# A change to a kernel

A Trainium2 kernel in Tile. Each change is traced through the code before it is run; then its result is given, and at the end why.

## The inputs

From the reference program:

~~~python
kernel_name = 'mk_adj_preln_d2_adj_256_8f8e17'
def setup_inputs(seed: int = 0):
    np.random.seed(seed)
    _w = jnp.asarray
    def _rec_inputs():
        import jax
        import jax.numpy as jnp
        _gk = jax.random.key(seed)
        x = -0.0005207 + 1.001 * jax.random.normal(jax.random.fold_in(_gk, 1), (8, 2048, 256), jnp.float32)
        _w = (1.0 + jnp.arange(2048, dtype=jnp.float32)) ** -0.5
        _w = _w / _w.mean()
        _pij = jnp.clip(0.0078125 * _w[:, None] * _w[None, :], 0.0, 1.0)
        _a = jax.random.uniform(jax.random.fold_in(_gk, 2), (2048, 2048)) < _pij
        adj = _a.astype(jnp.int32)
        return x, adj
    x, adj = _rec_inputs()
    def _L0_gnn_setup():
        import jax, jax.numpy as jnp
        import numpy as np
        import math
        CHUNK = 256
        NUM_HEADS = 4
        EPS = 1e-05
        key = jax.random.key(seed)
        ks = jax.random.split(key, 12)
        B, N, F = (4, 2048, 256)
        x = jax.random.normal(ks[0], (B, N, F), dtype=jnp.float32)
        adj_matrix = jax.random.randint(ks[1], (N, N), 0, 2, dtype=jnp.int32)
        s = 1.0 / math.sqrt(F)
        Wq = jax.random.normal(ks[2], (F, F), dtype=jnp.float32) * s
        bq = jnp.zeros((F,), dtype=jnp.float32)
        Wk = jax.random.normal(ks[3], (F, F), dtype=jnp.float32) * s
        bk = jnp.zeros((F,), dtype=jnp.float32)
        Wv = jax.random.normal(ks[4], (F, F), dtype=jnp.float32) * s
        bv = jnp.zeros((F,), dtype=jnp.float32)
        Wo = jax.random.normal(ks[5], (F, F), dtype=jnp.float32) * s
        bo = jnp.zeros((F,), dtype=jnp.float32)
        gamma = jnp.ones((F,), dtype=jnp.float32)
        beta = jnp.zeros((F,), dtype=jnp.float32)
        return {'x': x, 'adj_matrix': adj_matrix, 'Wq': Wq, 'bq': bq, 'Wk': Wk, 'bk': bk, 'Wv': Wv, 'bv': bv, 'Wo': Wo, 'bo': bo, 'gamma': gamma, 'beta': beta}
    _L0_gnn_all = _L0_gnn_setup()
    _L0_gnn_in = {k: v for k, v in _L0_gnn_all.items() if k in ('Wq', 'bq', 'Wk', 'bk', 'Wv', 'bv', 'Wo', 'bo', 'gamma', 'beta', )}
    del _L0_gnn_all
    def _L1_gnn_setup():
        import jax, jax.numpy as jnp
        import numpy as np
        IN_F = 256
        OUT_F = 256
        ALPHA = 0.01
        NEG_INF = -1000000000.0
        key = jax.random.key(seed)
        k_inp, k_adj, k_W, k_a = jax.random.split(key, 4)
        inp = jax.random.normal(k_inp, (8, 2048, IN_F), dtype=jnp.float32)
        adj = jax.random.randint(k_adj, (2048, 2048), 0, 2, dtype=jnp.int32)
        gain = 1.414
        lim_W = gain * np.sqrt(6.0 / (IN_F + OUT_F))
        W = jax.random.uniform(k_W, (IN_F, OUT_F), minval=-lim_W, maxval=lim_W, dtype=jnp.float32)
        lim_a = gain * np.sqrt(6.0 / (2 * OUT_F + 1))
        a = jax.random.uniform(k_a, (2 * OUT_F, 1), minval=-lim_a, maxval=lim_a, dtype=jnp.float32)
        return {'inp': inp, 'adj': adj, 'W': W, 'a': a}
    _L1_gnn_all = _L1_gnn_setup()
    _L1_gnn_in = {k: v for k, v in _L1_gnn_all.items() if k in ('W', 'a', )}
    del _L1_gnn_all
    return {
        "x": x,
        "adj": adj,
        "L0_gnn_Wq": _L0_gnn_in["Wq"],
        "L0_gnn_bq": _L0_gnn_in["bq"],
        "L0_gnn_Wk": _L0_gnn_in["Wk"],
        "L0_gnn_bk": _L0_gnn_in["bk"],
        "L0_gnn_Wv": _L0_gnn_in["Wv"],
        "L0_gnn_bv": _L0_gnn_in["bv"],
        "L0_gnn_Wo": _L0_gnn_in["Wo"],
        "L0_gnn_bo": _L0_gnn_in["bo"],
        "L0_gnn_gamma": _L0_gnn_in["gamma"],
        "L0_gnn_beta": _L0_gnn_in["beta"],
        "L1_gnn_W": _L1_gnn_in["W"],
        "L1_gnn_a": _L1_gnn_in["a"],
    }
~~~

## The kernel

This version passes the check below. Parts that the changes do not touch are left out, as marked.

~~~python
from contextlib import ExitStack
import concourse.bass as bass
import concourse.tile as tile
from concourse import mybir
from concourse.masks import make_identity
from concourse._compat import with_exitstack
F32 = mybir.dt.float32
BF16 = mybir.dt.bfloat16
I32 = mybir.dt.int32
I8 = mybir.dt.int8
AF = mybir.ActivationFunctionType
ALU = mybir.AluOpType
AX = mybir.AxisListType
PSUM = bass.MemoryType.PSUM
P = 128
# ... lines 16 to 22 left out
def gnn_two_layers(
# ... lines 24 to 35 left out
    gamma: bass.AP,
    beta: bass.AP,
# ... lines 38 to 40 left out
):
    nc = tc.nc
    B, N, F = x.shape
    FC = F // P
    DH = F // HEADS
    Q = P // 4
    NP = HEADS // 2
    NT = N // P
    NB = 512
    TB = NB // P
    NNB = N // NB
# ... lines 52 to 54 left out
    assert F == 256 and DH == 64 and N % NB == 0 and KT == 2
    const = ctx.enter_context(tc.tile_pool(name="const", bufs=1))
    xpool = ctx.enter_context(tc.tile_pool(name="xpool", bufs=2))
    small = ctx.enter_context(tc.tile_pool(name="small", bufs=4))
    ps = ctx.enter_context(tc.tile_pool(name="ps", bufs=2, space=PSUM))
    def ps_s():
        return ps.tile([P, 2, 512], F32, tag="s", name="ps_s")
    def ps_n():
        return ps.tile([P, 512], F32, tag="n", name="ps_n")
    def ps_t():
        return ps.tile([P, 512], F32, tag="t", name="ps_t")
    turn_about = [False, 0]
    def ps_m():
        if turn_about[0]:
            turn_about[1] += 1
# ... lines 70 to 81 stand in the diff
    make_identity(nc, ident)
    ident_b = const.tile([P, P], BF16, name="ident_b")
    nc.vector.tensor_copy(ident_b, ident)
    eps = const.tile([P, 1], F32, name="eps")
    nc.gpsimd.memset(eps, EPS)
    negshift = const.tile([P, 1], F32, name="negshift")
    nc.gpsimd.memset(negshift, -SHIFT)
    ones = const.tile([P, Q], F32, name="ones")
    nc.gpsimd.memset(ones, 1.0)
    wqT = const.tile([P, FC, F], F32, name="wqT")
    wkT = const.tile([P, FC, F], F32, name="wkT")
    wvT = const.tile([P, FC, F], F32, name="wvT")
    woT = const.tile([P, FC, F], F32, name="woT")
    w1s = const.tile([P, FC, F + 2], F32, name="w1s")
    kept = ctx.enter_context(tc.tile_pool(name="kept", bufs=1, space=bass.MemoryType.DRAM))
    bound_d = [kept.tile([P, NT, NB], I8, name=f"bound_d{nb}") for nb in range(NNB)]
    bounds, bounds1 = {}, {}
# ... lines 99 to 104 left out
    def store_bounds(nb):
        nc.sync.dma_start(bound_d[nb], bounds[nb])
    lone = const.tile([P, NT], F32, name="lone")
    missing = const.tile([P, NT, 2], F32, name="missing")
    g = const.tile([P, NT, F + 1], F32, name="g")
    nc.gpsimd.memset(g[:, :, F:F + 1], 1.0)
    def row(src):
        return bass.AP(tensor=src.tensor, offset=src.offset, ap=[[0, P], [1, F]])
    def row_bcast(src, name):
        t = const.tile([P, F], F32, name=name)
        nc.sync.dma_start(t, row(src))
        return t
    def column(src, name):
        t = const.tile([P, FC], F32, name=name)
        nc.sync.dma_start(t, src.rearrange("(c p) -> p c", p=P))
        return t
    def load_x(b, nb, tag, bufs):
        t = xpool.tile([P, TB, F], F32, tag=tag, name=tag, bufs=bufs)
        nc.sync.dma_start(t, x[b, nb * NB:(nb + 1) * NB, :].rearrange("(t p) f -> p t f", p=P))
        return t
    def hn_tile(name="hn"):
        return work.tile([P, 2, F], F32, tag="hn", name=name, bufs=5)
    def first(piece):
        piece.kind = "first"
        return piece
    def pe(piece):
        piece.kind = "pe"
        return piece
# ... lines 133 to 136 left out
    def load_output_weight(w):
        raw = hn_tile("raw")
        for c in range(FC):
# ... lines 140 to 145 left out
    def turn_weight(raw, wT):
        pt = ps_m()
        for di in range(FC):
            for do in range(FC):
                k = di * FC + do
                nc.tensor.transpose(pt[:, k * P:(k + 1) * P], raw[:, do, di * P:(di + 1) * P], ident)
        nc.vector.tensor_copy(wT.rearrange("p c f -> p (c f)"), pt)
    HALF = N // 2
    def load_rows(t, half):
        rows = xpool.tile([P, HALF], I32, tag="x", name="rows", bufs=NNB)
        nc.sync.dma_start(rows, adj[t * P:(t + 1) * P, half * HALF:(half + 1) * HALF])
        return rows
    def missing_of(rows, t, half):
        z = work.tile([P, HALF], BF16, tag="hn", name="z", bufs=5)
        nc.vector.tensor_scalar(
            z, rows, 0.0, 0.0, op0=ALU.is_equal, op1=ALU.add, accum_out=missing[:, t, half:half + 1]
        )
        return z
    def turn_missing(z):
        pt = ps.tile([P, 8, P], BF16, tag="t", name="ps_z")
        for k in range(8):
            nc.tensor.transpose(pt[:, k, :], z[:, k * P:(k + 1) * P], ident_b)
        return pt
    def keep_bounds(pt, t, half):
        nc.scalar.activation(
            bounds[t // TB][:, half * 8:(half + 1) * 8, (t % TB) * P:(t % TB + 1) * P], pt, AF.Copy,
            scale=-2.0 * CLIP * SC, bias=CLIP * SC,
        )
    def find_lone():
        nc.vector.tensor_reduce(lone, missing, AX.X, ALU.add)
        nc.vector.tensor_scalar(lone, lone, float(N), None, op0=ALU.is_equal)
    def adjacency(nb):
        got = {}
        parts = [(nb * TB + i, half) for i in range(TB) for half in range(2)]
        def load(i):
            got[i] = load_rows(*parts[i])
        def find(i):
            got[i] = missing_of(got[i], *parts[i])
        def turn(i):
            got[i] = turn_missing(got[i])
        def keep(i):
# ... lines 187 to 198 stand in the diff
        return todo
    def norm_stats(t4, mv, tiles):
        for t in tiles:
            stats = small.tile([P, 6], F32, tag="stats", name="stats")
            nc.vector.bn_stats(stats, t4[:, t, :])
            nc.vector.bn_aggr(mv[:, t, :], stats)
    def norm_power(mv, rn):
        nc.scalar.activation(rn[:, 0, :], mv[:, :, 1], AF.Ln, bias=eps)
        nc.scalar.activation(rn[:, 0, :], rn[:, 0, :], AF.Exp, scale=-0.5)
    def norm_shift(mv, rn):
        nc.vector.scalar_tensor_tensor(
            rn[:, 1, :], mv[:, :, 0], -1.0, rn[:, 0, :], op0=ALU.mult, op1=ALU.mult
        )
    def norm_tiles(tag, bufs):
        mv = small.tile([P, TB, 2], F32, tag="mv", name="mv")
        rn = small.tile([P, 2, TB], F32, tag=tag, name=tag, bufs=bufs)
        return mv, rn
    def normed(t4, rn, t2):
        hn = hn_tile()
        for i in range(2):
            t = 2 * t2 + i
            nc.scalar.activation(
                hn[:, i, :], t4[:, t, :], AF.Relu, bias=rn[:, 1, t:t + 1], scale=rn[:, 0, t:t + 1]
            )
        return hn
    def transposed(hns, c):
        pt = ps_m()
        for t in range(TB):
            nc.tensor.transpose(pt[:, t * P:(t + 1) * P], hns[t // 2][:, t % 2, c * P:(c + 1) * P], ident)
        return pt
    class Projection:
# ... lines 230 to 236 stand in the diff
            if tiles[0] == 0:
                self.mv[nb], self.rn[nb] = norm_tiles("krn", 2 * NNB)
            norm_stats(self.x[nb], self.mv[nb], tiles)
        def power(self, nb):
            norm_power(self.mv[nb], self.rn[nb])
        def shift(self, nb):
            norm_shift(self.mv[nb], self.rn[nb])
        def norm(self, nb, t2):
            self.hns.setdefault(nb, []).append(normed(self.x[nb], self.rn[nb], t2))
        def turn(self, nb, c):
            self.put(nb, c)
            self.take(nb, c)
# ... lines 249 to 260 stand in the diff
        def qk(self, nb, part=None, bank=ps_m):
            cols = slice(nb * NB, (nb + 1) * NB)
            for i, (w, b_c, dst) in enumerate(((wqT, bq_c, self.q), (wkT, bk_c, self.k))):
                for do in range(FC) if part in (None, i) else ():
                    pp = bank()
                    for di in range(FC):
                        nc.tensor.matmul(
                            pp, w[:, di, do * P:(do + 1) * P], self.hT[nb][:, di, :],
                            start=di == 0, stop=di == FC - 1,
                        )
                    nc.scalar.activation(dst[do][:, cols], pp, AF.Identity, bias=b_c[:, do:do + 1])
        def values(self, nb):
            if self.v is None:
                self.v = work.tile([P, NT, F], F32, tag="v", name="v", bufs=1)
            for t2 in range(TB // 2):
                pp = ps_m()
                for i in range(2):
                    t = 2 * t2 + i
                    for di in range(FC):
                        nc.tensor.matmul(
                            pp[:, i * F:(i + 1) * F], self.hT[nb][:, di, t * P:(t + 1) * P], wvT[:, di, :],
                            start=di == 0, stop=di == FC - 1,
                        )
                t0 = nb * TB + 2 * t2
                nc.vector.tensor_tensor(
                    self.v[:, t0:t0 + 2, :], pp.rearrange("p (i f) -> p i f", i=2),
                    bv_r[:, None, :].to_broadcast([P, 2, F]), op=ALU.add,
                )
    SYNC = mybir.DependencyInfo(mybir.DependencyClass.Sync, mybir.DependencyReason.DATA)
    def fence(before, after):
        nop = nc.sync.nop()
        for x in before:
            tc.add_manual_dep(nop.ins, x.ins.name, SYNC, reason="both write one bank of PSUM")
        for x in after:
            tc.add_manual_dep(x.ins, nop.ins.name, SYNC, reason="both write one bank of PSUM")
    class Attention:
        STEPS = [(nb, j) for nb in range(NNB) for j in range(NCH)]
        ORDER = [(0, 1), (0, 0), (1, 1), (1, 0)]
        def __init__(self, proj):
            self.q, self.k, self.v = proj.q, proj.k, proj.v
            self.before, self.rest = {}, ()
            self.s, self.e, self.both, self.num, self.total, self.rz, self.prod, self.ctxT = ({} for _ in range(8))
        def logits(self, n, o, kt):
            nb, j = self.STEPS[n]
            p, i = self.ORDER[o]
            rows = slice(i * DH, (i + 1) * DH)
            if kt == 0:
                self.s[n, o] = ps_s()
# ... lines 309 to 314 left out
        def values(self, n, half, c, kt):
            nb, j = self.STEPS[n]
            rows = slice(half * DH, (half + 1) * DH)
            started = (n, c) in self.num
            if not started:
                self.num[n, c] = ps_n()
            made = []
            for h in range(HEADS):
                p, i = divmod(h, 2)
                at = h * DH + c * Q
                made.append(nc.tensor.matmul(
                    self.num[n, c][h * Q:(h + 1) * Q, :], self.v[rows, j * KT + kt, at:at + Q],
                    self.e[n, p][rows, i * KT + kt, :],
                    start=not started, stop=half == (1 if c else 0) and kt == KT - 1,
                ))
            return made
        def sums(self, n, half):
# ... lines 332 to 354 left out
        def add(self, n, p):
            self.both[n, p] = work.tile([P, 2, NB], F32, tag="both", name="both")
            e = self.e[n, p].rearrange("p (i k) q -> p k i q", k=KT)
            nc.gpsimd.tensor_tensor(self.both[n, p], e[:, 0], e[:, 1], op=ALU.add)
# ... lines 359 to 377 left out
        def begin(self, f, pieces=()):
            self.run(pieces, "first")
            if self.has(f - 3):
                made = {}
                for kt in range(KT):
                    for half, c in ((0, 0), (1, 1)):
                        made.setdefault(c, []).extend(self.values(f - 3, half, c, kt))
                for c in range(2):
                    fence(self.before.pop((f - 3, c)), made[c])
            if self.has(f - 1):
                self.clip(f - 1, 0)
            if self.has(f - 3):
                self.invert(f - 3)
            if self.has(f - 2):
                self.exponentials(f - 2, 3)
            if self.has(f - 1):
                self.exponentials(f - 1, 0)
            self.run(pieces, "pe")
            if self.has(f - 1):
                for kt in range(KT):
                    self.logits(f - 1, 1, kt)
                    self.logits(f - 1, 2, kt)
            if self.has(f - 3):
                self.scale(f - 3, 0)
                self.scale(f - 3, 1)
            if self.has(f - 2):
                self.add(f - 2, 1)
            if self.has(f - 3):
                self.gather(f - 3)
            self.rest = pieces
        def end(self, f, pieces=()):
# ... lines 409 to 416 left out
            if self.has(f - 2):
                made = {}
                for kt in range(KT):
                    for half, c in ((0, 1), (1, 0)):
                        made.setdefault(c, []).extend(self.values(f - 2, half, c, kt))
# ... lines 422 to 425 left out
            if self.has(f - 2):
                sums = self.sums(f - 2, 1)
# ... lines 428 to 431 left out
            self.run(pieces, None)
            self.run(pieces, "pe")
            if self.has(f - 2):
                fence(sums, self.sums(f - 2, 0))
            if self.has(f):
                self.logits(f, 0, 1)
            if self.has(f - 1):
                self.clip(f - 1, 3)
                self.add(f - 1, 0)
        @staticmethod
        def run(pieces, kind):
            for piece in pieces:
                if getattr(piece, "kind", None) == kind:
                    piece()
    class Between:
        def __init__(self, nb, proj, attention, sd, sums):
            self.nb, self.proj, self.attention, self.sd, self.sums = nb, proj, attention, sd, sums
            self.hn0, self.pp, self.hns = {}, {}, []
        def load(self):
            self.x4 = load_x(self.proj.b, self.nb, "x", NNB)
        def residual(self, t2):
            self.hn0[t2] = normed(self.x4, self.proj.rn[self.nb], t2)
        def output(self, t2):
            ctxT = self.attention.ctxT[self.nb]
            pp = self.pp[t2] = ps_m()
            for i in range(2):
                t = 2 * t2 + i
                for c in range(FC):
                    nc.tensor.matmul(
                        pp[:, i * F:(i + 1) * F], ctxT[:, c, t * P:(t + 1) * P], woT[:, c, :],
                        start=c == 0, stop=c == FC - 1,
                    )
        def take(self, t2):
            if t2 == 0:
                self.o4 = work.tile([P, TB, F], F32, tag="o4", name="o4", bufs=1)
                self.mv, self.rn = norm_tiles("rn", 4)
            nc.vector.tensor_tensor(
                self.o4[:, 2 * t2:2 * t2 + 2, :], self.pp[t2].rearrange("p (i f) -> p i f", i=2),
                self.hn0[t2], op=ALU.add,
            )
        def bias(self, t2):
            hn = self.hn0[t2]
            nc.vector.tensor_tensor(hn, hn, bo_r[:, None, :].to_broadcast([P, 2, F]), op=ALU.add)
        def stats(self, tiles):
            norm_stats(self.o4, self.mv, tiles)
        def power(self):
            norm_power(self.mv, self.rn)
        def shift(self):
            norm_shift(self.mv, self.rn)
        def scaled(self, tiles):
            for t in tiles:
                o = self.o4[:, t, :]
# ... lines 484 to 499 stand in the diff
            norm_stats(self.x4, self.mv1, tiles)
        def power1(self):
            norm_power(self.mv1, self.rn1)
        def shift1(self):
            norm_shift(self.mv1, self.rn1)
# ... lines 505 to 516 stand in the diff
            for di in range(FC):
                nc.tensor.matmul(
                    pp[:, 0:F + 2], self.hT[:, di, t * P:(t + 1) * P], w1s[:, di, :],
                    start=di == 0, stop=di == FC - 1,
                )
        def keep(self, t):
            pp = self.pp[t]
# ... lines 524 to 564 stand in the diff
            self.b, self.blocks, self.sd, self.sums = b, blocks, sd, sums
            self.src = {}
            self.cd = small.tile([P, 2, NT], F32, tag="cd", name="cd", bufs=2)
        def mean(self):
            hsum = self.hsum
            pm = ps_m()[:, 0:F]
            for c in range(FC):
                nc.tensor.matmul(
                    pm, hsum[:, c:c + 1].to_broadcast([P, P]), w1s[:, c, 0:F], start=c == 0, stop=c == FC - 1
                )
            self.average = work.tile([P, F], F32, tag="mean", name="mean", bufs=1)
            nc.scalar.activation(self.average, pm, AF.Relu, scale=1.0 / N)
        def total(self):
            hsum = self.hsum = small.tile([P, FC], F32, tag="hsum", name="hsum", bufs=1)
            nc.vector.tensor_reduce(hsum, self.sums.rearrange("p n c -> p c n"), AX.X, ALU.add)
        def targets(self, t0=0, t1=NT):
            d = self.sd[:, 1, t0:t1]
            nc.scalar.activation(self.cd[:, 0, t0:t1], d, AF.Exp)
            nc.scalar.activation(self.cd[:, 1, t0:t1], d, AF.Exp, scale=SLOPE, bias=negshift)
        def sources(self, nb):
            pt = ps_m() if nb < 2 or nb % 2 else ps_s()[:, 0, :]
            for i in range(TB):
                t = TB * nb + i
                nc.tensor.transpose(
                    pt[:, i * P:(i + 1) * P], self.sd[:, 0, t:t + 1].to_broadcast([P, P]), ident
                )
            self.src[nb] = work.tile([P, NB], F32, tag="hn", name="src", bufs=5)
            nc.scalar.activation(self.src[nb], pt, AF.Exp, scale=1.0 - SLOPE, bias=negshift)
        def weights(self, nb, j4):
            w = work.tile([P, 4, NB], F32, tag="e", name="w", bufs=5)
            for i in range(4):
                j = 4 * j4 + i
                nc.vector.tensor_scalar(
                    w[:, i, :], self.src[nb], self.cd[:, 0, j:j + 1], self.cd[:, 1, j:j + 1],
                    op0=ALU.mult, op1=ALU.max,
                )
                if i % 2:
                    two = w[:, i - 1:i + 1, :]
                    nc.vector.scalar_tensor_tensor(
                        two, bounds1[nb][:, j - 1:j + 1, :], 0.0, two, op0=ALU.is_gt, op1=ALU.mult
                    )
            return w
        def accumulators(self, nb):
            if nb % 2 == 0:
                return [a[:, i, :] for a in (ps_s(), ps_s()) for i in range(2)]
            return [ps_n(), ps_t(), ps_n(), ps_t()]
        def products(self, accs, w, j4):
            pairs = [(i, t) for i in range(4) for t in range(TB)]
            if 4 * j4 + 4 == NT:
                pairs = [(i, t) for t in range(TB) for i in range(4)]
            for i, t in pairs:
                j = 4 * j4 + i
                nc.tensor.matmul(
                    accs[t][:, 0:F + 1], w[:, i, t * P:(t + 1) * P], g[:, j, :],
                    start=j == 0, stop=j == NT - 1,
                )
        def finish(self, nb, accs, store=False):
            x4 = self.blocks[nb].x4
            for t in range(TB):
                acc = accs[t]
                rz = small.tile([P, 1], F32, tag="rz1", name="rz1")
                nc.vector.tensor_scalar(rz, acc[:, F:F + 1], 1e-37, None, op0=ALU.max)
                nc.vector.reciprocal(rz, rz)
                r = work.tile([P, F], F32, tag="r", name="r")
                nc.scalar.activation(r, acc[:, 0:F], AF.Relu, scale=rz)
                nc.vector.scalar_tensor_tensor(
                    r, self.average, lone[:, nb * TB + t:nb * TB + t + 1], r, op0=ALU.mult, op1=ALU.add
                )
                nc.gpsimd.tensor_tensor(x4[:, t, :], x4[:, t, :], r, op=ALU.add)
                if store:
                    at = (nb * TB + t) * P
                    nc.sync.dma_start(out[self.b, at:at + P, :], x4[:, t, :])
        def store(self, nb):
            nc.sync.dma_start(
                out[self.b, nb * NB:(nb + 1) * NB, :].rearrange("(t p) f -> p t f", p=P), self.blocks[nb].x4
            )
    E = mybir.EngineType
    ctx.enter_context(tc.manual_schedule(engines={E.PE, E.DVE, E.Activation, E.Pool, E.SP}))
    STEPS = len(Attention.STEPS)
    STEPS2 = 2 * STEPS
    HALVES = STEPS2 + 6
    PER = STEPS2 // NNB
# ... lines 647 to 656 left out
    nearest = [(t, half) for t in range(TB) for half in range(2)]
    rows = {i: load_rows(*nearest[i]) for i in range(4)}
    proj.stats(0, range(TB))
    proj.power(0)
    for name, wT in (("q", wqT), ("k", wkT), ("v", wvT)):
        turn_weight(raws[name], wT)
    proj.shift(0)
# ... lines 664 to 669 left out
    gamma_r = row_bcast(gamma, "gamma_r")
    beta_r = row_bcast(beta, "beta_r")
    found = {i: missing_of(rows.pop(i), *nearest[i]) for i in range(2)}
    bounds[0] = bound_tile()
    proj.stats(1, range(TB))
    proj.power(1)
    proj.shift(1)
    for nb in range(NNB):
        for i in (2 * nb, 2 * nb + 1):
            keep_bounds(turn_missing(found.pop(i)), *nearest[i])
            if i + 4 < len(nearest):
                rows[i + 4] = load_rows(*nearest[i + 4])
        if nb + 1 < NNB:
            proj.norm(nb + 1, 0)
        proj.qk(nb, bank=ps_h)
        if nb + 1 < NNB:
            proj.norm(nb + 1, 1)
            for i in (2 * nb + 2, 2 * nb + 3):
                found[i] = missing_of(rows.pop(i), *nearest[i])
            if nb + 2 < NNB:
                proj.load(nb + 2)
            proj.turn(nb + 1, 0)
            proj.turn(nb + 1, 1)
            if nb + 2 < NNB:
                proj.stats(nb + 2, range(TB))
                proj.power(nb + 2)
                proj.shift(nb + 2)
        proj.values(nb)
    def layer1_weight():
        nc.sync.dma_start(w1s[:, :, 0:F], w1.rearrange("(c p) f -> p c f", p=P))
    def layer1_vector(i):
        a_r = work.tile([P, F], F32, tag="r", name="a_r")
        nc.sync.dma_start(a_r, row(a1[i * F:(i + 1) * F, 0]))
        prod = hn_tile("prod")
        for c in range(FC):
            nc.vector.scalar_tensor_tensor(
                prod[:, c, :], w1s[:, c, 0:F], 1.0, a_r, op0=ALU.mult, op1=ALU.mult,
                accum_out=w1s[:, c, F + i:F + i + 1],
            )
    once = {
        1: [lambda: raws.update(o=load_output_weight(wo)), layer1_weight],
        2: [lambda: store_bounds(0)],
        5: [pe(lambda: turn_weight(raws["o"], woT))],
        6: [lambda: layer1_vector(0)],
        7: [lambda: layer1_vector(1)],
        HALVES - PER: [find_lone],
    }
    for nb in range(1, NNB):
        for n, pieces in sorted(adjacency(nb).items()):
# ... lines 719 to 736 stand in the diff
        ws, accs = {}, {}
# ... lines 738 to 748 stand in the diff
        if b == 0:
# ... lines 750 to 791 stand in the diff
                for piece in todo.pop(n):
                    piece()
        for f in range(2, STEPS + 3):
# ... lines 795 to 817 stand in the diff
        last.take(1)
# ... lines 819 to 843 stand in the diff
        if ahead:
            ahead.norm(3, 0)
            ahead.norm(3, 1)
            ahead.qk(2)
        last.norm1(0)
# ... lines 849 to 866 stand in the diff
            one.targets()
# ... lines 868 to 887 stand in the diff
                one.sources(nb + 1)
            one.products(accs[nb], ws.pop(i), j4)
            if j4 == 0 and nb > 0:
                one.finish(nb - 1, accs[nb - 1])
            if j4 == 0 and nb > 0 and nb + 1 < NNB:
                fetch(bounds1, nb + 1)
            if ahead and (nb, j4) == (NNB - 1, 0):
# ... lines 895 to 917 stand in the diff
]
def kernel(**inputs):
    import numpy as _np
    import concourse.bacc as _bacc
    import concourse.tile as _tile
    from concourse import mybir as _mybir
    from concourse.bass_utils import run_bass_kernel_spmd as _run
    nc = _bacc.Bacc("TRN2", target_bir_lowering=False, num_devices=1)
    arrays, args = {}, []
    for name in _INS:
        a = _np.ascontiguousarray(inputs[name])
        arrays[f"in_{name}_dram"] = a
        args.append(nc.dram_tensor(f"in_{name}_dram", a.shape, _mybir.dt.from_np(a.dtype), kind="ExternalInput").ap())
    shape = tuple(arrays["in_x_dram"].shape)
    args.append(nc.dram_tensor("out_0_dram", shape, F32, kind="ExternalOutput").ap())
# ... lines 933 to 936 left out
~~~

## The check

Each version is built for the chip and then run in the instruction-level simulator with its race detector on. The run must end, and the outputs must be finite and agree with the reference within bounds. A version can fail by a data race, a semaphore race, a deadlock, NaN or inf, wrong values, a read of memory that it has not written, or a refusal by the build. The simulator fills memory that was never written with NaN and refuses most reads of bytes that still belong to an earlier tile. Tile gives a tile its slot at its first write; tiles of one tag take their slots in the order in which the code first writes them, while other ready work may be reordered; a deadlock over slots is found when the kernel is built.

## Change 1, to the kernel above

~~~diff
--- before.py
+++ after.py
@@ -70,12 +70,8 @@
             if turn_about[1] % 2:
                 return ps_n()
         return ps_t()
-    halves = []
     def ps_h():
-        if not halves:
-            t = ps_s()
-            halves.extend([t[:, 0, :], t[:, 1, :]])
-        return halves.pop(0)
+        return ps_s()[:, 0, :]
     nc.scalar.preload_act_table_set("natural_log_exp_and_others")
     work = ctx.enter_context(tc.tile_pool(name="work", bufs=2, reuse_waits="tile"))
     ident = const.tile([P, P], F32, name="ident")
@@ -187,12 +183,13 @@
             if i == 0:
                 bounds[nb] = bound_tile()
             keep_bounds(got.pop(i), *parts[i])
-        loads = [-2, -1, 3, 4, 6, 8, 10, 12]
-        turns = [3, 4, 6, 8, 10, 12, 14, 15]
+        loads = [-3, -2, 1, 2, 5, 6, 9, 10]
+        finds = [0, 1, 2, 3, 8, 9, 10, 11]
+        turns = [2, 2, 4, 4, 10, 10, 12, 12]
         todo = {}
-        for i, (l, t) in enumerate(zip(loads, turns)):
+        for i, (l, f, t) in enumerate(zip(loads, finds, turns)):
             todo.setdefault(l, []).append(lambda i=i: load(i))
-            todo.setdefault(t - 1, []).append(lambda i=i: find(i))
+            todo.setdefault(f, []).append(lambda i=i: find(i))
             todo.setdefault(t, []).append(pe(lambda i=i: turn(i)))
             todo.setdefault(t + 1, []).append(first(lambda i=i: keep(i)))
         todo.setdefault(17, []).append(lambda: store_bounds(nb))
@@ -230,7 +227,7 @@
         def __init__(self, b):
             self.b = b
             self.q = self.k = self.v = None
-            self.x, self.mv, self.rn, self.hns, self.hT = {}, {}, {}, {}, {}
+            self.x, self.mv, self.rn, self.hns, self.hT, self.pt = ({} for _ in range(6))
         def load(self, nb):
             self.x[nb] = load_x(self.b, nb, "xp", 2)
         def stats(self, nb, tiles):
@@ -249,12 +246,12 @@
         def put(self, nb, c):
             if c == 0:
                 self.hT[nb] = work.tile([P, FC, NB], F32, tag="hT", name="hT")
-            self.pt = transposed(self.hns[nb], c)
+            self.pt[c] = transposed(self.hns[nb], c)
         def take(self, nb, c):
             if c == 0:
-                nc.vector.tensor_copy(self.hT[nb][:, 0, :], self.pt)
+                nc.vector.tensor_copy(self.hT[nb][:, 0, :], self.pt.pop(c))
             else:
-                nc.scalar.activation(self.hT[nb][:, 1, :], self.pt, AF.Copy)
+                nc.scalar.activation(self.hT[nb][:, 1, :], self.pt.pop(c), AF.Copy)
         def tiles(self):
             self.q = [work.tile([P, N], F32, tag=f"q{i}", name=f"q{i}", bufs=1) for i in range(NP)]
             self.k = [work.tile([P, N], F32, tag=f"k{i}", name=f"k{i}", bufs=1) for i in range(NP)]
@@ -484,16 +481,15 @@
                 nc.scalar.activation(
                     o, o, AF.Identity, bias=self.rn[:, 1, t:t + 1], scale=self.rn[:, 0, t:t + 1]
                 )
-        def gamma(self):
-            nc.vector.tensor_tensor(
-                self.o4, self.o4, gamma_r[:, None, :].to_broadcast([P, TB, F]), op=ALU.mult
-            )
-        def beta(self):
-            nc.vector.tensor_tensor(
-                self.x4, self.x4, beta_r[:, None, :].to_broadcast([P, TB, F]), op=ALU.add
-            )
-        def add(self):
-            nc.vector.tensor_tensor(self.x4, self.x4, self.o4, op=ALU.add)
+        def gamma(self, t2):
+            o = self.o4[:, 2 * t2:2 * t2 + 2, :]
+            nc.vector.tensor_tensor(o, o, gamma_r[:, None, :].to_broadcast([P, 2, F]), op=ALU.mult)
+        def beta(self, t2):
+            x2 = self.x4[:, 2 * t2:2 * t2 + 2, :]
+            nc.vector.tensor_tensor(x2, x2, beta_r[:, None, :].to_broadcast([P, 2, F]), op=ALU.add)
+        def add(self, t2):
+            two = slice(2 * t2, 2 * t2 + 2)
+            nc.vector.tensor_tensor(self.x4[:, two, :], self.x4[:, two, :], self.o4[:, two, :], op=ALU.add)
         def stats1(self, tiles):
             if tiles[0] == 0:
                 self.mv1, self.rn1 = norm_tiles("rn", 4)
@@ -505,12 +501,13 @@
         def norm1(self, t2):
             self.hns.append(normed(self.x4, self.rn1, t2))
         def turn1(self, c):
-            self.pt = transposed(self.hns, c)
+            self.pt = getattr(self, "pt", {})
+            self.pt[c] = transposed(self.hns, c)
         def keep1(self, c):
             if c == 0:
                 self.hT = work.tile([P, FC, NB], F32, tag="hT", name="hT")
             nc.scalar.activation(
-                self.hT[:, c, :], self.pt, AF.Copy, accum_out=self.sums[:, self.nb, c:c + 1]
+                self.hT[:, c, :], self.pt.pop(c), AF.Copy, accum_out=self.sums[:, self.nb, c:c + 1]
             )
         def values(self, t):
             pp = self.pp[t] = ps_m()
@@ -524,41 +521,59 @@
             at = self.nb * TB + t
             nc.scalar.activation(g[:, at, 0:F], pp[:, 0:F], AF.Copy)
             nc.vector.tensor_copy(self.sd[:, :, at], pp[:, F:F + 2])
+        def ends(self, part):
+            if part == 0:
+                self.turn1(0)
+                self.keep1(0)
+                self.turn1(1)
+                self.keep1(1)
+            else:
+                for t in range(TB):
+                    self.values(t)
+                    self.keep(t)
         def beside(self):
+            late = self.nb == NNB - 2
+            m = 17 if late else 21
             todo = {
-                -1: [self.load],
-                1: [lambda: self.residual(0)],
-                2: [lambda: self.residual(1)],
-                3: [lambda: self.bias(0)],
-                4: [lambda: self.bias(1)],
-                5: [self.beta],
-                6: [pe(lambda: self.output(0))],
-                7: [first(lambda: self.take(0)), pe(lambda: self.output(1))],
-                8: [first(lambda: self.take(1))],
-                9: [lambda: self.stats(range(0, 2))],
-                10: [lambda: self.stats(range(2, 4))],
-                11: [self.power],
-                12: [self.shift],
-                13: [lambda: self.scaled(range(0, 2))],
-                14: [lambda: self.scaled(range(2, 4))],
-                15: [self.gamma],
-                16: [self.add],
-                17: [lambda: self.stats1(range(0, 2))],
-                18: [lambda: self.stats1(range(2, 4))],
-                19: [self.power1],
-                20: [self.shift1],
+                -3: [self.load],
+                -1: [lambda: self.residual(0)],
+                0: [lambda: self.residual(1)],
+                1: [lambda: self.bias(0)],
+                2: [lambda: self.bias(1)],
+                3: [lambda: self.beta(0)],
+                4: [lambda: self.beta(1)],
+                6: [pe(lambda: self.output(0)), pe(lambda: self.output(1))],
+                7: [first(lambda: self.take(0)), first(lambda: self.take(1))],
+                13: [self.power],
+                14: [self.shift],
+                15: [lambda: self.scaled(range(0, 2))],
+                16: [lambda: self.scaled(range(2, 4))],
             }
-            if self.nb < NNB - 2:
-                todo.update({
-                    21: [lambda: self.norm1(0)],
-                    22: [lambda: self.norm1(1)],
-                    24: [pe(lambda: self.turn1(0))],
-                    25: [first(lambda: self.keep1(0)), pe(lambda: self.turn1(1))],
-                    26: [first(lambda: self.keep1(1))],
-                })
+            for t in range(TB):
+                todo[9 + t] = [lambda t=t: self.stats([t])]
+            def at(n, *pieces):
+                todo.setdefault(n, []).extend(pieces)
+            at(m, lambda: self.gamma(0))
+            at(m + 1, lambda: self.gamma(1))
+            if late:
+                at(19, lambda: self.add(0))
+                at(20, lambda: self.add(1))
+                return todo
+            at(24, lambda: self.add(0))
+            at(25, lambda: self.add(1))
+            for t in range(TB):
+                at(26 + t, lambda t=t: self.stats1([t]))
+            at(30, self.power1)
+            at(31, self.shift1)
+            at(32, lambda: self.norm1(0))
+            at(33, lambda: self.norm1(1))
+            if self.nb == 0:
+                for c in range(FC):
+                    at(36, pe(lambda c=c: self.turn1(c)))
+                    at(37, first(lambda c=c: self.keep1(c)))
                 for t in range(TB):
-                    todo.setdefault(26 + t, []).append(pe(lambda t=t: self.values(t)))
-                    todo.setdefault(27 + t, []).append(first(lambda t=t: self.keep(t)))
+                    at(40 + t // 2 * 2, pe(lambda t=t: self.values(t)))
+                    at(41 + t // 2 * 2, first(lambda t=t: self.keep(t)))
             return todo
     class Layer1:
         def __init__(self, b, blocks, sd, sums):
@@ -719,18 +734,18 @@
             once.setdefault(max((nb - 1) * PER + n, 0), []).extend(pieces)
     for piece in once.pop(0):
         piece()
-    stored = []
     projs = {0: proj, 1: Projection(1)}
     att = Attention(proj)
     att.begin(0)
     att.end(0)
     att.begin(1)
     att.end(1)
+    unfinished = None
     for b in range(B):
         sd = small.tile([P, 2, NT], F32, tag="sd", name="sd", bufs=2)
         sums = small.tile([P, NNB, FC], F32, tag="sums", name="sums", bufs=2)
         blocks = [Between(nb, projs[b], att, sd, sums) for nb in range(NNB)]
-        mid, last = blocks[NNB - 2:]
+        low, mid, last = blocks[NNB - 3:]
         ahead = projs.get(b + 1)
         one = Layer1(b, blocks, sd, sums)
         pieces1 = [(nb, j4) for nb in range(NNB) for j4 in range(NT // 4)]
@@ -738,11 +753,12 @@
         todo = {}
         def at(n, *pieces):
             todo.setdefault(n, []).extend(pieces)
+        def weights(i):
+            ws[i] = one.weights(*pieces1[i])
         def early(i):
             one.products(accs[0], ws.pop(i), i)
         def fetch(of, nb):
             of[nb] = fetch_bounds(nb)
-        at(5, *stored)
         for nb in range(NNB - 1):
             for n, pieces in blocks[nb].beside().items():
                 at((nb + 1) * PER + n, *pieces)
@@ -750,42 +766,41 @@
             for n, pieces in once.items():
                 at(n, *pieces)
             for nb in range(NNB):
-                n = 12 * nb + 8
-                at(n - 5, lambda nb=nb: ahead.load(nb))
-                at(n, lambda nb=nb: ahead.stats(nb, range(0, 2)))
-                at(n + 1, lambda nb=nb: ahead.stats(nb, range(2, 4)))
-                at(n + 2, lambda nb=nb: ahead.power(nb))
-                at(n + 3, lambda nb=nb: ahead.shift(nb))
+                n = 12 * nb + 5
+                at(n - 2, lambda nb=nb: ahead.load(nb))
+                for t in range(TB):
+                    at(n + t, lambda nb=nb, t=t: ahead.stats(nb, [t]))
+                at(n + 4, lambda nb=nb: ahead.power(nb))
+                at(n + 5, lambda nb=nb: ahead.shift(nb))
         else:
-            at(5, lambda: fetch(bounds, 1))
-            at(PER + 3, lambda: fetch(bounds, 2))
-            at(2 * PER + 3, lambda: fetch(bounds, 3))
-        at(3 * PER + 3, lambda: fetch(bounds1, 0))
+            at(6, lambda: fetch(bounds, 1))
+            at(PER + 4, lambda: fetch(bounds, 2))
+            at(2 * PER + 4, lambda: fetch(bounds, 3))
+        at(3 * PER + 4, lambda: fetch(bounds1, 0))
         at(STEPS2 + 2, lambda: fetch(bounds1, 1))
-        at(STEPS2 - 8, last.load)
-        at(STEPS2 - 5, lambda: last.residual(0))
-        at(STEPS2 - 4, lambda: last.residual(1))
-        at(STEPS2 - 3, lambda: last.bias(0))
-        at(STEPS2 - 2, lambda: last.bias(1))
-        at(STEPS2 + 3, last.beta)
+        at(STEPS2 - 6, last.load)
+        at(STEPS2 - 1, lambda: last.residual(0))
+        at(STEPS2, lambda: last.residual(1))
+        at(STEPS2 + 1, lambda: last.bias(0))
+        at(STEPS2 + 2, lambda: last.bias(1))
+        at(STEPS2 + 3, lambda: last.beta(0))
+        at(STEPS2 + 4, lambda: last.beta(1))
+        at(STEPS2 + 2, pe(lambda: low.turn1(0)), pe(lambda: low.turn1(1)))
+        at(STEPS2 + 3, first(lambda: low.keep1(0)), first(lambda: low.keep1(1)))
         if ahead:
             at(STEPS2 - 14, lambda: ahead.load(0))
             at(STEPS2 - 13, lambda: ahead.load(1))
             at(STEPS2 - 11, lambda: ahead.norm(0, 0))
             at(STEPS2 - 10, lambda: ahead.norm(0, 1))
-            at(STEPS2 - 2, pe(lambda: ahead.put(0, 0)))
-            at(STEPS2 - 1, first(lambda: ahead.take(0, 0)), pe(lambda: ahead.put(0, 1)))
-            at(STEPS2, first(lambda: ahead.take(0, 1)))
+            for c in range(FC):
+                at(STEPS2 - 2, pe(lambda c=c: ahead.put(0, c)))
+                at(STEPS2 - 1, first(lambda c=c: ahead.take(0, c)))
             at(STEPS2 + 2, pe(lambda: ahead.tiles()), pe(lambda: ahead.qk(0, 0, ps_h)), lambda: ahead.norm(1, 0))
             at(STEPS2 + 3, pe(lambda: ahead.qk(0, 1, ps_h)), lambda: ahead.norm(1, 1))
         else:
-            at(STEPS2 + 1, lambda: one.targets(0, 2 * TB))
-            at(STEPS2 + 2, pe(lambda: one.sources(0)))
-            def begin1():
-                accs[0] = one.accumulators(0)
-                ws[0] = one.weights(0, 0)
-                early(0)
-            at(STEPS2 + 3, pe(begin1))
+            at(STEPS2 - 1, lambda: one.targets(0, TB))
+            at(STEPS2, pe(lambda: one.sources(0)))
+            at(STEPS2 + 3, lambda: weights(0))
         turn_about[0] = False
         for n in sorted(todo):
             if n < 4:
@@ -795,23 +810,26 @@
             if f == STEPS + 2:
                 turn_about[0] = True
             att.begin(f, todo.pop(2 * f, []))
+            if unfinished:
+                unfinished()
+                unfinished = None
             att.end(f, todo.pop(2 * f + 1, []))
         assert not todo
         if ahead:
             ahead.load(2)
             ahead.turn(1, 0)
             ahead.turn(1, 1)
+        low.ends(1)
+        mid.stats1(range(TB))
+        mid.power1()
+        mid.shift1()
+        if ahead:
+            ahead.values(0)
+        else:
+            accs[0] = one.accumulators(0)
+            early(0)
         mid.norm1(0)
         mid.norm1(1)
-        if ahead:
-            ahead.values(0)
-        else:
-            ws[1] = one.weights(0, 1)
-            early(1)
-        mid.turn1(0)
-        mid.keep1(0)
-        mid.turn1(1)
-        mid.keep1(1)
         last.output(0)
         last.output(1)
         last.take(0)
@@ -819,25 +837,31 @@
         if ahead:
             ahead.norm(2, 0)
             ahead.norm(2, 1)
-            ahead.load(3)
-        for t in range(TB):
-            mid.values(t)
-            mid.keep(t)
+        else:
+            one.targets(TB, 2 * TB)
+            weights(1)
+        mid.ends(0)
         if ahead:
             ahead.qk(1)
         else:
-            one.targets(2 * TB, 3 * TB)
-            ws[2] = one.weights(0, 2)
+            early(1)
         last.stats(range(TB))
         last.power()
         last.shift()
         last.scaled(range(TB))
-        if ahead:
+        mid.ends(1)
+        if ahead:
+            ahead.load(3)
             ahead.turn(2, 0)
             ahead.turn(2, 1)
             ahead.values(1)
-        last.gamma()
-        last.add()
+        else:
+            one.targets(2 * TB, 3 * TB)
+            weights(2)
+            early(2)
+        for t2 in range(2):
+            last.gamma(t2)
+            last.add(t2)
         last.stats1(range(TB))
         last.power1()
         last.shift1()
@@ -849,18 +873,11 @@
         last.norm1(1)
         if ahead:
             ahead.values(2)
-        else:
-            early(2)
-        last.turn1(0)
-        last.keep1(0)
-        last.turn1(1)
-        last.keep1(1)
+        last.ends(0)
         if ahead:
             ahead.turn(3, 0)
             ahead.turn(3, 1)
-        for t in range(TB):
-            last.values(t)
-            last.keep(t)
+        last.ends(1)
         one.total()
         if ahead:
             ahead.qk(3, 0)
@@ -868,20 +885,22 @@
             one.sources(0)
             one.sources(1)
             ahead.qk(3, 1)
-            ws[0] = one.weights(0, 0)
+            weights(0)
             one.mean()
+            weights(1)
             ahead.values(3)
         else:
             one.targets(3 * TB, NT)
             one.sources(1)
-            ws[3] = one.weights(0, 3)
+            weights(3)
             one.mean()
+            weights(4)
         far = projs[b + 2] = Projection(b + 2) if b + 2 < B else None
         for i, (nb, j4) in enumerate(pieces1):
             if not ahead and i < 3:
                 continue
-            if i + 1 < len(pieces1):
-                ws[i + 1] = one.weights(*pieces1[i + 1])
+            if i + 2 < len(pieces1):
+                weights(i + 2)
             if nb not in accs:
                 accs[nb] = one.accumulators(nb)
             if j4 == 1 and nb + 1 < NNB and nb + 1 not in one.src:
@@ -895,23 +914,27 @@
                 fetch(bounds, 0)
             if j4 == 1 and nb > 0:
                 one.store(nb - 1)
-            if far and j4 == 1:
-                far.load(nb)
-            if far and j4 == 2:
-                far.stats(nb, range(TB))
-                far.power(nb)
-            if far and j4 == 3:
-                far.shift(nb)
-            if ahead and i == len(pieces1) - 3:
+            if far and i in (0, 2, 5, 8):
+                far.load((0, 2, 5, 8).index(i))
+            if far and i in (1, 3, 6, 9):
+                n = (1, 3, 6, 9).index(i)
+                far.stats(n, range(TB))
+                far.power(n)
+                far.shift(n)
+            if ahead and i == len(pieces1) - 4:
                 att = Attention(ahead)
                 att.begin(0)
                 att.end(0)
+            if ahead and i == len(pieces1) - 3:
+                att.begin(1)
             if ahead and i == len(pieces1) - 2:
-                att.begin(1)
-        if ahead:
-            att.end(1)
-        one.finish(NNB - 1, accs[NNB - 1], store=not ahead)
-        stored = [lambda one=one: one.store(NNB - 1)]
+                att.end(1)
+        if ahead:
+            def unfinished(one=one, acc=accs[NNB - 1]):
+                one.finish(NNB - 1, acc)
+                one.store(NNB - 1)
+        else:
+            one.finish(NNB - 1, accs[NNB - 1], store=True)
 _INS = [
     "x", "adj", "L0_gnn_Wq", "L0_gnn_bq", "L0_gnn_Wk", "L0_gnn_bk", "L0_gnn_Wv", "L0_gnn_bv",
     "L0_gnn_Wo", "L0_gnn_bo", "L0_gnn_gamma", "L0_gnn_beta", "L1_gnn_W", "L1_gnn_a",
~~~

### Trace

1. The diff hunk by hunk.
- `ps_h`: returns one bank of a fresh tile of tag "s" on every call.
- `adjacency`: new `loads`, `finds`, `turns`; tags "x", "hn", "t".
- `Projection`: `self.pt` becomes a dict keyed by c; tag "t".
- `Between.gamma`, `beta`, `add`: take half `t2` of `o4` and `x4`.
- `turn1`, `keep1`: `pt` keyed by c.
- `ends`, `beside`: new step numbers; tags "hn", "t", "hT", "o4", "mv", "rn", "x" among others.
- Main loop: `unfinished` replaces `stored`; `low` is added; `weights(i)` helper.
- Steps before the tail: fetches, `last`, `ahead`, `sources(0)`, `weights(0)` move.
- Tail: order of `low.ends`, `mid.ends`, `last.ends`, `early`.
- Layer 1 loop: `weights(i + 2)`, `far` loads, attention warm-up one piece earlier, deferred last `finish`.

2. Constants. N = 2048, so NT = 16, NNB = 4 and TB = 4. NCH is in a left-out line, but `self.v[rows, j * KT + kt, ...]` indexes a [P, 16, F] tile with KT = 2, and the keys must all be covered, so NCH = 8. A larger NCH would run past `v`. Then STEPS = 32, STEPS2 = 64, PER = 16. Piece n = 2f runs in `begin(f)` or, of kind None, presumably later through `self.rest = pieces`; n = 2f + 1 runs in `end(f)`. The calls `begin(f)` and `end(f)` that take these pieces therefore follow each other in program order, and `manual_schedule` names PE, DVE, Activation, Pool and SP, so each of these engines issues in the order written.

3. `ps_h`. Tag "s" has 2 slots of two banks. `qk` makes four tiles per call or two per part; each is filled by two matmuls and read at once by the ScalarE Identity. The third tile waits for the first read, which stands earlier in the code. It closes there: no reader follows a later writer.

4. `adjacency`, tag "hn" with 5 slots. First trip at n = 0 to 4: z0, `raw` for `wo` (n = 1), z1, then z2 and z3 after `turn` of z0 and z1 at n = 2. That is five tiles at most. Second trip: residual at 15 and 16 hold two until 23; z at 16 and 17 free at 18; z at 18 and 19 free at 20. Four or five live, so it fits.

5. Tag "t", two slots. Adjacency turns land at 2, 4, 10, 12 mod 16, outputs at 22, 38, 54, `turn1` of block 0 at 52, values at 56 and 58, `ahead.put` at 62, `low.turn1` at 66. No two share an n, each pair is read by a `first` piece at n + 1. Whether `sums` takes tag "t", and where `end` runs the "first" pieces, stands in left-out lines; nothing printed contradicts it.

6. `pt` as a dict: `put(nb, 0)` and `put(nb, 1)` run at 62, `take` pops 0 and 1 at 63. `turn1` makes its dict with `getattr`, `keep1` pops. Every key is written before it is popped.

7. `beside`, tag "o4". Question: do two blocks' `o4` overlap now that `add` moved from 16 to 24 and 25? The tile is made in `take`:
`self.o4 = work.tile([P, TB, F], F32, tag="o4", name="o4", bufs=1)`.
One slot only. Pieces are placed by `at((nb + 1) * PER + n, *pieces)`.
- Block 0, base 16: `take(0)`, `take(1)` at 23; stats 25 to 28; scaled 31, 32; `gamma` at 16 + 21 = 37 and 38; `add(0)` at 16 + 24 = 40, `add(1)` at 41.
- Block 1, base 32: `take(0)` at 32 + 7 = 39.
So block 1 first writes its `o4` at 39, in `end(19)`, while block 0's `o4` is still read by `self.o4[:, two, :]` in `add` at 40 and 41.

8. Test of that suspicion. `take` writes `o4` with `nc.vector.tensor_tensor`; `add` reads the old `o4` with `nc.vector.tensor_tensor` too. The old tile can give up its slot only after all its accessors, the last being block 0's `add(1)`. The new tile's first write needs that slot. Both stand on the VectorE queue, the write ahead of the read, and the Trainium skill's PSUM page describes the VectorE queue as strict FIFO. The write waits for a read that cannot be issued until the write has gone. Reordering cannot save it, since the engine is under the manual schedule. Could the adds run early? They are kind None at n = 40 and 41, and no line runs pieces of n = 40 before `end(19)` has run those of 39, whose `take` is a `first` piece.

9. Cross-check with the old places: `add` stood at 16, block 0 at 32, and block 1 began `o4` at 39, so the old interval ended before. Now the interval is 7 to 25, longer than PER = 16 allows (it must end before 23). Block 1 to block 2 repeats it: `add` at 56 and 57 against `take` at 48 + 7 = 55. Only block 2, with `late`, differs: `add` at 67 and 68, before `last.take` in the tail.

10. Layer 1 prefetch. `weights(i + 2)` holds at most three "e" tiles; `weights(8)` at i = 6 finds `src[2]` from i = 5 and `bounds1[2]` from i = 4; `weights(12)` at i = 10 finds `src[3]` from i = 9. In the last batch, `weights(0)` needs columns 0 to 3 of `cd`, which `targets(0, TB)` at 63 writes after block 0's `keep` at 57 and 59. These hold.

11. `unfinished`. Accumulators of nb = 3 hold both "n" and both "t" slots until the call between `begin(2)` and `end(2)`. In batches after the first no piece up to n = 4 uses those tags; `begin(2)` uses "s" for logits, and the `values` of `end(2)` take "n" after the emitted `finish`. The `x` slots are next loaded at n = 13. Closed.

12. "hn" in the tail: `last` holds two, `low` two at 64 and 65, freed at 66; in the last batch `src[0]` makes five. It fits exactly.

13. Weighing. Bank, slot and name checks elsewhere close on the printed lines. The `o4` order does not depend on timing: one slot, one in-order engine, new write before old read, already in batch 0. It is a cycle found when the kernel is built, before any value could be wrong. The forecast is a deadlock over the slot of "o4".

Verdict before the run: it deadlocks (chance of passing: 4 in 100).

### Result

The version deadlocked.

~~~text
DeadlockException: Deadlock detected!
Tile both_2848 (needed by I-2849, InstTensorTensor from kernel.py::355) is waiting for a slot of tag 'both' (without tag= or offset=, a tile's tag is its name) of pool 'work' (bufs=2); all of that tag's slots are held by both_2726, both_2784.
Tile o4_2789 (needed by I-2792, InstTensorTensor from kernel.py::465) is waiting for a slot of tag 'o4' (without tag= or offset=, a tile's tag is its name) of pool 'work' (bufs=1); all of that tag's slots are held by o4_1785.
Tile ps_t_2822 (needed by I-2823, InstMatmult from kernel.py::333) is waiting for a slot of tag 't' of pool 'ps' (bufs=2); all of that tag's slots are held by ps_t_2753, ps_t_2758.
If the tiles on a line above must be live at the same time, raise bufs= for their tag or give some of them another tag.
  line 956, in kernel: with _tile.TileContext(nc) as tc:
~~~

## Trying a fix

Steps 7 to 9: o4_2789 is block 1's `take`, o4_1785 block 0's tile; the `ps_t` and `both` lines follow from it. The adds must precede offset 23. Same slip with two "hT" slots: `ahead.turn(1, 0)` precedes `low.ends(1)` and `ahead.values(0)`, whose tiles hold both.

~~~diff
--- before.py
+++ after.py
@@ -534,5 +534,5 @@
         def beside(self):
             late = self.nb == NNB - 2
-            m = 17 if late else 21
+            m = 17 if late else 18
             todo = {
                 -3: [self.load],
@@ -560,6 +560,6 @@
                 at(20, lambda: self.add(1))
                 return todo
-            at(24, lambda: self.add(0))
-            at(25, lambda: self.add(1))
+            at(20, lambda: self.add(0))
+            at(21, lambda: self.add(1))
             for t in range(TB):
                 at(26 + t, lambda t=t: self.stats1([t]))
@@ -818,7 +818,8 @@
         if ahead:
             ahead.load(2)
+        low.ends(1)
+        if ahead:
             ahead.turn(1, 0)
             ahead.turn(1, 1)
-        low.ends(1)
         mid.stats1(range(TB))
         mid.power1()
~~~

Block 0's adds now stand at 36 and 37, before block 1's `take` at 39; blocks 1 and 2 likewise at 52 and 53 against 55. `low.ends(1)` now frees its "hT" slot before `ahead.turn(1, 0)` asks for one, while `ahead.hT[0]` keeps the other. No tile or buffer is added, so space is unchanged. The remaining risk is a slot of "e", "t" or the bounds whose count rests on left-out lines. Chance of passing: 77 in 100.

The patched version passed the check.

The run confirms that the patched version builds and passes; it was not run on a chip. The patch cures the fault: `o4` now ends before the next block needs its slot. It gives up part of the change, as `gamma` moves three steps earlier and `add` four, and it puts `low.ends(1)` before the turns. Moving `ahead.values(0)` ahead of `ahead.turn(1, 0)` was another place for "hT". That was not tried, and no run tested the `low.ends(1)` hunk alone.

## Why change 1 failed

The deciding rule comes from the code and the message: a tile that takes the only slot must be written after the holder's last access in the engine's fixed order. In the first kernel the one-slot line also stood, protected by `16: [self.add]`.

The second rule, from the printed lines alone, is the same for two slots: a third "hT" tile may be written only after one of the two holders has been read for the last time. Before the change block 1 kept no "hT" tile into the tail.

On a chip. The build stops while the instructions are being ordered, so no program exists and nothing reaches a chip.

The trace in hindsight. Steps 7 and 8 decided it, and step 9 holds too.

Step 13's claim that the slot checks elsewhere close proves false: tag "hT", which has the two slots of `work`, was not checked. In the tail of change 1 the third matmul tile of `low.ends(1)` needs the PSUM slot that the stalled copy of `ahead.turn(1, 0)` has yet to free, so on the printed lines this is a second cycle, which the message does not report. The patched version removes it, but no run showed it alone.

NCH = 8 in step 2 was inferred around a left-out line. Step 5 left open whether `sums` takes tag "t" and where `end` runs its pieces. The message does show a matmul waiting for "t", at a source line that falls in the lines left out after `def sums`, so `sums` likely uses that tag; where the pieces run stays unsettled.

To carry over. When a change moves steps of a software pipeline whose stages repeat at a fixed period, compare each tile's span from first write to last access with that period times its tag's `bufs`, where the tag gets one tile a period. Where the new tile's first write and the last access of the old tile whose slot it needs share a manually scheduled engine, that access must come first in that order. Where they are on different engines, follow the waits between those engines, since a cycle can close through another tag's slots, as with "hT". Count the tiles of each tag again where the pipeline runs into its tail.
